# A change to a kernel

A Trainium2 kernel in raw Bass. Each change is traced through the code before it is run; then its result is given, and at the end why.

## The inputs

From the reference program:

~~~python
kernel_name = 'mk_early_fusion_d1_tok_img512_r4_7e329e'
~~~

The reference program's inputs, by name, type and shape:

~~~text
x: float32 [8, 1, 128, 128]
txt: float32 [8, 128, 128]
L0_tok_W1_w: float32 [128, 256]
L0_tok_W1_b: float32 [128]
L0_tok_W1_sw: float32 [128, 256]
L0_tok_W1_sb: float32 [128]
L0_tok_W2_w: float32 [128, 256]
L0_tok_W2_b: float32 [128]
L0_tok_W2_sw: float32 [128, 256]
L0_tok_W2_sb: float32 [128]
L0_tok_W3_w: float32 [128, 128]
L0_tok_W3_b: float32 [128]
L0_tok_eps_in1: float32 [256]
L0_tok_eps_out1: float32 [128]
L0_tok_eps_in2: float32 [256]
L0_tok_eps_out2: float32 [128]
L0_attn_Wq: float32 [128, 256]
L0_attn_bq: float32 [256]
L0_attn_Wk: float32 [128, 256]
L0_attn_bk: float32 [256]
L0_attn_Wv: float32 [128, 128]
L0_attn_bv: float32 [128]
L0_ffn_gate_w: float32 [8, 128]
L0_ffn_w1: float32 [8, 512, 128]
L0_ffn_w2: float32 [8, 128, 512]
L0_ffn_w3: float32 [8, 512, 128]
L0_ffn_sw1: float32 [512, 128]
L0_ffn_sw2: float32 [128, 512]
~~~

## The kernel

This version passes the check below. Parts that the changes do not touch are left out, as marked.

~~~python
import math
import numpy as np
import concourse.bass as bass
from concourse import mybir
from contextlib import ExitStack
B, IMG_SIDE, PATCH = 8, 128, 16
SIDE = IMG_SIDE // PATCH
N_IMG, N_TXT = SIDE * SIDE, 128
SEQ = N_IMG + N_TXT
D = 128
T = B * SEQ // 128
PAIRS = B // 2
TJ = 3
PT = TJ * 128
HEADS, DH = 8, 16
HS = 2 * HEADS
HSC = 8
LAM = 0.5
KC = PATCH * PATCH // 128
E, I = 8, 512
IC = I // 128
SLOT_TILES = (B * SEQ + E * 127) // 128
EPS = 1e-5
NPART = 3
Q_PARTS = (0, 1, 2, 0, 1, 0)
K_PARTS = (2, 1, 0, 1, 0, 0)
Q_COPIES = ((48, 0, 32), (80, 0, 16))
K_COPIES = ((48, 16, 32), (80, 32, 16))
SROWS = 16 * len(K_PARTS)
SHALF = SEQ - 128
W_COLS = dict(wq=2 * D, wk=2 * D, wv=D, w3=D, sw1=I, sw2=IC * D, gate=E)
C_COLS = dict(ident=128, tri=128, ones=128, pe=128, tile_no=SLOT_TILES, prio=E, token=T)
XW = D + 1
HB = XW + D
NSEP = 3
T_EARLY, T_POOL = 9, 12
NO_TOKEN = 4096.0
GROUPS = (slice(0, 2 * N_IMG), slice(2 * N_IMG, 4 * N_IMG), slice(4 * N_IMG, B * N_IMG))
REST = slice(2 * N_IMG, B * N_IMG)
LN_FIRST, LN_TEXT, LN_LAST = (3, 4, 5), (6, 8, 9, 11), (7, 10)
N_COLS = dict(ei1=KC, ei2=KC, eo1=1, eo2=1, b1=1, sb1=1, b2=1, sb2=1, bq=2, bk=2)
def columns(cols):
    at, out = 0, {}
    for name, n in cols.items():
        out[name] = slice(at, at + n)
        at += n
    return out, at
def build_kernel(nc, xT, txt, wn, npack, rows, wpack, cpack, w13, w2, out):
    F32, BF16 = mybir.dt.float32, mybir.dt.bfloat16
    I32, U32 = mybir.dt.int32, mybir.dt.uint32
    ALU, ACT, AX = mybir.AluOpType, mybir.ActivationFunctionType, mybir.AxisListType
    WC, WN = columns(W_COLS)
    CC, CN = columns(C_COLS)
    NC_, NN = columns(N_COLS)
    hx_dram = nc.dram_tensor("hx_scratch", [B * SEQ + 1, XW], F32, kind="Internal").ap()
    hb_dram = nc.dram_tensor("hb_scratch", [B * SEQ + 1, HB], F32, kind="Internal").ap()
    ctx = ExitStack()
    with ctx:
        def sb(name, shape, dt=F32):
            return ctx.enter_context(nc.sbuf_tensor(name, shape, dt))
        def sem(name):
            return ctx.enter_context(nc.semaphore(name))
        bank = [ctx.enter_context(nc.psum_tensor(f"bank{i}", [128, 512], F32)) for i in range(8)]
        NST = 3
        SF = HS * PT // 2
        stacks = sb("stacks", [128, 2 * NST * 2 * SF], BF16)
        words = stacks[:, :].bitcast(F32)
        free_q = words[:, 4 * SF:5 * SF]
        free_k = words[:, 5 * SF:6 * SF]
        WSET = 2 * SF
        assert E * 2 * I + E * IC * D == 2 * WSET and 6 * 2 * I == WSET
        w13_sb = words[:, WSET:WSET + E * 2 * I].rearrange("p (e m i) -> p e m i", e=E, m=2)
        w2_sb = words[:, WSET + E * 2 * I:3 * WSET].rearrange("p (e c d) -> p e c d", e=E, c=IC)
        x_sb = free_k[:, 0:1024].rearrange("p (c t) -> p c t", c=KC)
        wn_sb = free_k[:, 1024:2048].rearrange("p (m c n) -> p m c n", m=4, c=KC)
        np_sb = sb("np_sb", [128, NN])
        rows_sb = sb("rows_sb", [128, 2, 128])
        wp_sb = sb("wp_sb", [128, WN])
        c_sb = sb("c_sb", [128, CN])
        def W(name):
            return wp_sb[:, WC[name]]
        def C(name):
            return c_sb[:, CC[name]]
        def N(name):
            return np_sb[:, NC_[name]]
        ident = C("ident")
        noise = sb("noise", [128, 6])
        nz_abs, nz_y, nz_u = [sb(f"nz{i}", [128, 6]) for i in range(3)]
        diag = sb("diag", [128, 2, 128])
        wq_s = sb("wq_s", [128, 2 * D])
        hv = sb("hv", [128, T])
        wt = free_k[:, 2048:2304].rearrange("p (c n) -> p c n", c=KC)
        w1n = free_k[:, 2304:2560].rearrange("p (c n) -> p c n", c=KC)
        w2n = free_k[:, 2560:2816].rearrange("p (c n) -> p c n", c=KC)
        bn_ = sb("bn_", [128, 2])
        bq4 = sb("bq4", [128, 2])
        peb = sb("peb", [128, 128])
        g_sb = free_q[:, 0:512]
# ... lines 99 to 112 left out
        NF = 4
        NW = 3
# ... lines 115 to 126 left out
        GH = TJ * HEADS // 2
        p_ring = sb("p_ring", [128, 2, GH, 2, SEQ])
# ... lines 129 to 161 left out
        def carve(where, *shape):
            space, at = spaces[where]
            n = math.prod(shape)
            spaces[where][1] += n
            v = space[:, at:at + n]
            names = "abc"[:len(shape)]
            return v.rearrange(f"p ({' '.join(names)}) -> p {' '.join(names)}", **dict(zip(names, shape)))
        a_sh = carve("stack", 3, IC, 512)
        xs = carve("exp", SLOT_TILES, HB)
        x_first = carve("exp", NSEP, HB)
        NXT = 3
        xsT = carve("exp", NXT, D)
        sA = carve("exp", 2, I)
        gT = carve("exp", 2, I)
        NY = 4
        y_sb = carve("exp", NY, D)
        AHEAD = 6
# ... lines 179 to 221 left out
        id_done, out_id, base_st = sem("id_done"), sem("out_id"), sem("base_st")
        based = [sem(f"based{i}") for i in range(NSEP)]
        stored = [sem(f"stored{i}") for i in range(NY)]
        INIT = 3
        CASTS = 3
        STACK_DMAS = len(Q_COPIES) + len(K_COPIES)
        def proj_items(p):
            return [("proj", p, n) for n in range(5)]
# ... lines 230 to 239 left out
        LAST_OUT = (0, 2, 1)
        misc_order += [("out", PAIRS - 1, j) for j in range(TJ)] + [("hnT", 0, 3)]
        misc_no = {item: n for n, item in enumerate(misc_order)}
        SH_BANKS = (0, 2, 3, 4, 5)
        last_bank = 6 + misc_no[("hnT", 0, 3)] % 2
        SY_BANKS = (13 - last_bank, last_bank, 0)
        UP_BANKS, XT_BANK, Y_BANKS, RANK_BANK = ((2, 3), (4, 5)), 1, (6, 7), 1
        TURN_HEADS = (3, 4, 7)
        OUT_HEADS = (2, 2, 3)
        def av_head(half):
            return 2 if half == 2 * PAIRS - 2 else 4 * (half % 2) + 3
        def mbank(item):
            return bank[6 + misc_no[item] % 2]
        def evacuated(item):
            kind, p, n = item
            if kind == "proj":
                return (f_done, 4 * (p - 1) + n + 1) if n < 4 else (v_done, p + 1)
            if kind == "hnT":
                return hnT_done, copies(PAIRS + n)
            return (mx_evac, 2 * p + n + 1) if kind == "max" else (out_read, TJ * p + n + 1)
        ORDER = (0, 2, 1)
        def batches(j):
            return {0: [(0, 128, 0)], 1: [(0, SHALF, 0), (SHALF, 128 - SHALF, 1)], 2: [(0, 128, 1)]}[j]
        def copies(n):
            return n + 2
# ... lines 265 to 277 left out
            def ones_rows(b):
                v = k_st[b][SROWS:SROWS + NPART, :, :].rearrange("p g t -> p (g t)").rearrange("p (a c) -> p a c", c=128)
                o = ones_b[SROWS:SROWS + NPART, :].rearrange("p (a c) -> p a c", a=1).to_broadcast([NPART, HS * PT // 128, 128])
                sp.dma_start(v, o).then_inc(ones_done, 16)
# ... lines 282 to 300 left out
            def copy_blocks(p, ch):
                b = p % NST
                sp.wait_ge(part_ld[b][ch], 16 * 2 * NPART * (p // NST + 1))
                for st, copies in ((q_st[b], Q_COPIES), (k_st[b], K_COPIES)):
                    for to, at, n in copies:
                        sp.dma_start(st[to:to + n, HSC * ch:HSC * (ch + 1), :], st[at:at + n, HSC * ch:HSC * (ch + 1), :]).then_inc(stack_ld[b][ch], 16)
# ... lines 307 to 328 left out
            def load_down(e):
                sp.dma_start(w2_sb[:, e:e + 2, :, :], w2[e:e + 2, :, :, :].rearrange("e p c d -> p e c d")).then_inc(w_ld, 16)
            hx_v = hx_dram[1:B * SEQ + 1, :].rearrange("(t p) x -> p t x", p=128)
            hb_v = hb_dram[1:B * SEQ + 1, :].rearrange("(t p) x -> p t x", p=128)
            for e in range(0, E, 2):
                sp.wait_ge(st_ready, TJ * HEADS * 3 + 6 + 3 * (e // 2))
                load_down(e)
            for a, b in ((0, 6), (6, 9), (9, 12)):
                sp.wait_ge(hn_ready, 2 * TJ + b)
                sp.dma_start(hx_v[:, a:b, :], hn[:, a:b, :]).then_inc(rows_st, 16)
                sp.dma_start(hb_v[:, a:b, 0:XW], hn[:, a:b, :]).then_inc(rows_st, 16)
            for tc in range(3):
                sp.wait_ge(sh_add, tc + 1)
                sp.dma_start(hb_v[:, 4 * tc:4 * tc + 4, XW:HB], h[:, 4 * tc:4 * tc + 4, :]).then_inc(base_st, 16)
        @block.gpsimd
        def _(pool):
            steps = [0]
            def link(ins):
                steps[0] += 1
                ins.then_inc(pool_step, 1)
                pool.wait_ge(pool_step, steps[0])
            pool.memset(vaug[:, :, :, DH + 1:32], 0.0).then_inc(init_done, 1)
            pool.memset(vaug[:, :, :, DH:DH + 1], 1.0).then_inc(init_done, 1)
            pool.memset(one8[:, :], 1.0).then_inc(init_done, 1)
            link(pool.memset(empty[:, :], 0.0))
            pool.memset(empty[:, D:XW], NO_TOKEN).then_inc(zero_done, 1)
            pool.wait_ge(zero_done, 1)
            def split(r):
                pool.wait_ge(f_done, r - 3)
                pool.wait_ge(hi_done, r - 3)
                f, pr = f_ring[:, r % NF, :], parts[:, r % NF, :, :]
                link(pool.tensor_tensor(r1[:, :], f, pr[:, 0, :], ALU.subtract))
                link(pool.tensor_scalar(pr[:, 1, :], r1[:, :], 1.0, 0.0, ALU.mult, ALU.add))
                pool.tensor_tensor(pr[:, 2, :], r1[:, :], pr[:, 1, :], ALU.subtract).then_inc(split_done[r % NF], 1)
                pool.wait_ge(split_done[r % NF], r // NF + 1)
            pool.wait_ge(ld_c, 16)
            for dst, name in ((ident_b, "ident"), (tri_b, "tri"), (ones_b, "ones")):
                pool.tensor_copy(dst[:, :], C(name)).then_inc(cast_done, 1)
            pool.wait_ge(init_done, INIT)
            pool.wait_ge(cast_done, CASTS)
            for r in (2, 3):
                f, pr = f_ring[:, r, :], parts[:, r, :, :]
                pool.wait_ge(r1_done, r + 1)
                pool.tensor_scalar(pr[:, 1, :], f, 1.0, 0.0, ALU.mult, ALU.add).then_inc(mid1_done, 1)
                pool.wait_ge(mid1_done, r - 1)
                pool.tensor_tensor(pr[:, 2, :], f, pr[:, 1, :], ALU.subtract).then_inc(split_done[r], 1)
                pool.wait_ge(split_done[r], 1)
            for r in range(4, 4 * PAIRS):
                split(r)
            pool.wait_ge(lane_no_done, 1)
            for t in range(T_POOL):
                pool.wait_ge(lane_done, 1 if t < T_EARLY else 2)
                pool.tensor_scalar(lanes[:, t, :], lane_no[:, :], lane_f[:, t:t + 1], None, ALU.is_equal).then_inc(lanes_pool, 1)
            def gather(dst, src, t, done):
                pool.indirect_dma_start(out=dst, out_offset=None, in_=src, in_offset=bass.IndirectOffsetOnAxis(ap=id_u[:, t:t + 1], axis=0),
                                        bounds_check=B * SEQ, oob_is_err=False).then_inc(done, 16)
            def gather_rows(t):
                gather(xs[:, t, :], hb_dram, t, x_ld[t])
            pool.wait_ge(id_done, 1)
            pool.wait_ge(rows_st, 16 * 8)
            for t in range(NSEP):
                gather(xs[:, t, 0:XW], hx_dram, t, x_ld[t])
            pool.wait_ge(base_st, 16 * 3)
            for t in range(NSEP):
                gather(x_first[:, t, :], hb_dram, t, based[t])
                gather_rows(t + NSEP)
            for t in range(SLOT_TILES):
                pool.wait_ge(out_id, t + 1)
                pool.wait_ge(y_cp, t + 1)
                pool.indirect_dma_start(out=out, out_offset=bass.IndirectOffsetOnAxis(ap=out_u[:, t:t + 1], axis=0), in_=y_sb[:, t % NY, :], in_offset=None,
                                        bounds_check=B * SEQ - 1, oob_is_err=False).then_inc(stored[t % NY], 16)
                if t + AHEAD < SLOT_TILES:
                    gather_rows(t + AHEAD)
            for i in range(NY):
                pool.wait_ge(stored[i], 16 * len(range(i, SLOT_TILES, NY)))
        @block.scalar
        def _(act):
            act.dma_start(x_sb, xT).then_inc(ld_x, 16)
            act.dma_start(wp_sb[:, :], wpack).then_inc(ld_wp, 16)
            def exp_gate(i):
                c = (GROUPS[0], REST)[i]
                act.wait_ge(gm_done, i + 1)
                act.activation(ex[:, c], gm[:, c], ACT.Exp).then_inc(ex_done, 1)
            def gather_second(part):
                for m, st, order in ((0, q_st[0], Q_PARTS), (1, k_st[0], K_PARTS)):
                    if part < 2:
                        act.wait_ge((hi0_done, mid1_done)[part], (3, 1)[part] + m)
                    else:
                        act.wait_ge(split_done[2 + m], 1)
                    j = order.index(part)
                    act.dma_start(st[16 * j:16 * (j + 1), HSC:HS, :].rearrange("p g t -> p (g t)"), parts[:, 2 + m, part, :]).then_inc(part_ld[0][1], 16)
            def normalise(ts, k):
                act.wait_ge(lnb_done, k)
                for t in ts:
                    act.activation(hn[:, t, 0:D], h[:, t, :], ACT.Identity, bias=ln_b[:, t:t + 1], scale=rstd[:, t:t + 1]).then_inc(hn_act, 1)
            def copy_hnT(n):
                if n >= PAIRS:
                    act.wait_ge(misc_ready, misc_no[("hnT", 0, n - PAIRS)] + 1)
                else:
                    act.wait_ge(tr_done, copies(n))
                c = PT * (n % PAIRS)
                src = mbank(("hnT", 0, n - PAIRS)) if n >= PAIRS else bank[(5, 4)[n % 2]]
                act.activation(hnT[:, c:c + PT], src[:, 0:PT], ACT.Copy).then_inc(hnT_done, 1)
            def copy_hnT0_txt():
                act.wait_ge(tr_done, 1)
                act.activation(hnT[:, 0:PT].rearrange("p (j t) -> p j t", j=TJ)[:, 0:TJ:2, :], bank[7][:, 0:256].rearrange("p (j t) -> p j t", j=2), ACT.Copy)\
                    .then_inc(hnT_done, 1)
            def copy_hnT0_img():
                act.wait_ge(tr_done, 2)
                act.activation(hnT[:, 128:256], bank[4][:, 128:256], ACT.Copy).then_inc(hnT_done, 1)
            def bias_of(n):
                return N("bk")[:, n // 2:n // 2 + 1] if n % 2 else bq4[:, n // 2:n // 2 + 1]
            def hi0(n):
                act.wait_ge(misc0_ready, n + 1)
                act.activation(parts[:, n, 0, :], bank[PROJ0_BANKS[n]][:, 0:PT], ACT.Identity, bias=bias_of(n)).then_inc(hi0_done, 1)
            def mid0(n):
                act.wait_ge(r1_done, n + 1)
                act.activation(parts[:, n, 1, :], f_ring[:, n, :], ACT.Copy).then_inc(mid0_done, 1)
            def evac_proj(p, n):
                r = 4 * p + n
                item = ("proj", p, n)
                act.wait_ge(misc_ready, misc_no[item] + 1)
                act.wait_ge(part_ld[(p - 1) % NST][n // 2], 16 * 2 * NPART * ((p - 1) // NST + 1))
                for dst, done in ((parts[:, r % NF, 0, :], hi_done), (f_ring[:, r % NF, :], f_done)):
                    act.activation(dst, mbank(item)[:, 0:PT], ACT.Identity, bias=bias_of(n)).then_inc(done, 1)
            def evac_max(p, ch):
                item = ("max", p, ch)
                act.wait_ge(misc_ready, misc_no[item] + 1)
                if p >= 1:
# ... lines 458 to 464 left out
            def exp(p, hd, i):
                g = TJ * (HEADS * p + hd) + i
                act.wait_ge(st_ready, g + 1)
                half = g // GH
                if half >= 2:
                    act.wait_ge(av_done, 3 * (half - 1))
                act.activation(p_ring[:, half % 2, TJ * (hd % 4) + ORDER[i], :, :], bank[2 + g % 2][:, 0:2 * SEQ].rearrange("p (s q) -> p s q", s=2),
                               ACT.Exp).then_inc(exp_done, 1)
            def evac_av(half, bb):
                act.wait_ge(av_done, 3 * (half + 1))
                if half >= 2 and half % 2 == 0 and bb == 0:
                    act.wait_ge(misc_ready, misc_no[("out", half // 2 - 1, TJ - 1)] + 1)
                act.activation(oT[:, half % 2, :, SEQ * bb:SEQ * (bb + 1)],
                               bank[4 + bb][:, 0:2 * SEQ].rearrange("p (s q) -> p s q", s=2), ACT.Copy).then_inc(av_free[bb], 1)
            exp_gate(0)
            act.wait_ge(ld_wp, 16)
            act.activation(wq_s[:, :], W("wq"), ACT.Copy, scale=DH ** -0.5).then_inc(wq_done, 1)
            copy_hnT0_txt()
            copy_hnT0_img()
            act.wait_ge(bq_done, 1)
            hi0(0)
            hi0(1)
            mid0(0)
            mid0(1)
            hi0(2)
            hi0(3)
            exp_gate(1)
            for part in range(NPART):
                gather_second(part)
            normalise(LN_TEXT, 1)
            copy_hnT(1)
            for n in range(4):
                evac_proj(1, n)
            normalise(LN_LAST, 2)
            evac_max(0, 0)
            copy_hnT(2)
            copy_hnT(3)
            for p in range(PAIRS):
                for hd in range(HEADS):
                    half = 2 * p + hd // 4
                    exp(p, hd, 0)
                    if hd in (1, 2) and p + 2 < PAIRS:
                        evac_proj(p + 2, 2 * hd - 1)
                    if hd == av_head(half) and half >= 1:
                        evac_av(half - 1, 0)
                    exp(p, hd, 1)
                    if hd == 1:
                        evac_max(p, 1)
                    if hd == av_head(half) and half >= 1:
                        evac_av(half - 1, 1)
                    exp(p, hd, 2)
                    if hd in (0, 1) and p + 2 < PAIRS:
                        evac_proj(p + 2, 2 * hd)
                    if hd == 5 and p + 1 < PAIRS:
                        evac_max(p + 1, 0)
                    if hd in TURN_HEADS and p == PAIRS - 1:
                        copy_hnT(PAIRS + TURN_HEADS.index(hd))
            evac_av(2 * PAIRS - 1, 0)
            evac_av(2 * PAIRS - 1, 1)
            def gelu(k):
                act.wait_ge(sh_mm, k + 1)
                tc, ic = divmod(k, IC)
                act.activation(a_sh[:, tc, ic, :], bank[SH_BANKS[k % 5]][:, :], ACT.Gelu).then_inc(sh_act, 1)
            for k in range(6):
                gelu(k)
            copy_hnT(PAIRS + 3)
            for k in range(6, 3 * IC):
                gelu(k)
            def silu(t):
                act.wait_ge(up_a, t + 1)
                if t >= 2:
                    act.wait_ge(gated, t - 1)
                act.activation(sA[:, t % 2, :], bank[UP_BANKS[0][t % 2]][:, :], ACT.Silu).then_inc(silu_done, 1)
            def take_weights(t):
                if t >= NW:
                    act.wait_ge(up_b, t - NW + 1)
                e = act.value_load(et_i[0:1, t:t + 1], min_val=0, max_val=E - 1)
                act.activation(w13_now[t % NW].rearrange("p m i -> p (m i)"), w13_sb[:, bass.ds(e, 1), :, :].rearrange("p a m i -> p (a m i)"), ACT.Copy)\
                    .then_inc(w_cp, 1)
            act.wait_ge(w_ld, 16 * 12)
            act.wait_ge(et_done, 1)
            take_weights(0)
            take_weights(1)
            for t in range(SLOT_TILES):
                silu(t)
                if t + 2 < SLOT_TILES:
                    take_weights(t + 2)
        @block.vector
        def _(dve):
            steps = [0]
            def link(ins):
                steps[0] += 1
                ins.then_inc(dve_step, 1)
                dve.wait_ge(dve_step, steps[0])
            def rsqrt_steps(y, v, u):
                yield dve.tensor_scalar(y.bitcast(I32), v.bitcast(I32), -0.5, float(0x5F3759DF), ALU.mult, ALU.add)
                for _ in range(3):
                    yield dve.tensor_tensor(u, v, y, ALU.mult)
                    yield dve.scalar_tensor_tensor(u, u, -0.5, y, ALU.mult, ALU.mult)
                    yield dve.scalar_tensor_tensor(y, u, 1.5, y, ALU.add, ALU.mult)
            def rsqrt(y, v, u):
                for ins in rsqrt_steps(y, v, u):
                    link(ins)
            link(dve.memset(mv[:, :, :], 1.0))
            dve.wait_ge(ld_np, 16)
            eps = np_sb[:, 0:6]
            link(dve.tensor_scalar(nz_abs[:, :].bitcast(U32), eps.bitcast(U32), 0x7FFFFFFF, None, ALU.bitwise_and))
            rsqrt(nz_y[:, :], nz_abs[:, :], nz_u[:, :])
            link(dve.tensor_tensor(noise[:, :], eps, nz_y[:, :], ALU.mult))
            dve.wait_ge(ld_c, 16)
            for m in range(2):
                dve.tensor_scalar(diag[:, m, :], ident, noise[:, 4 + m:5 + m], None, ALU.mult).then_inc(diag_done, 1)
            hj = h[:, :, :].rearrange("p (a j) d -> p a j d", j=TJ)
            def ln_stats(ts):
                for t in ts:
                    ins = dve.bn_stats(stats[:, t, :], h[:, t, :])
                link(ins)
                for t in ts:
                    ins = dve.bn_aggr(mv[:, t, :], stats[:, t, :])
                link(ins)
            def ln_rstd(sl):
                link(dve.tensor_scalar(ve[:, sl], mv[:, sl, 1], EPS, None, ALU.add))
                rsqrt(rstd[:, sl], ve[:, sl], ln_u[:, sl])
            def ln_bias(sl):
                dve.scalar_tensor_tensor(ln_b[:, sl], mv[:, sl, 0], -1.0, rstd[:, sl], ALU.mult, ALU.mult).then_inc(lnb_done, 1)
            def ln_apply(ts):
                for t in ts:
                    dve.tensor_scalar(hn[:, t, 0:D], h[:, t, :], mv[:, t, 0:1], rstd[:, t:t + 1], ALU.subtract, ALU.mult)\
                        .then_inc(hn_ready, 1)
            dve.wait_ge(ld_wn, 16)
# ... lines 595 to 607 left out
            def gate_in(i):
                c = (GROUPS[0], REST)[i]
                n = c.stop - c.start
                dve.wait_ge(tok_mm, 2 * i + 1)
                dve.tensor_scalar(gm[:, c], bank[2 * i][:, 0:n], bn_[:, 0:1], 20.0, ALU.add, ALU.min).then_inc(gm_done, 1)
            def tok_bank(i, m):
                at = GROUPS[i].start - (REST.start if i else 0)
                return bank[2 * (i > 0) + m][:, at:at + GROUPS[i].stop - GROUPS[i].start]
            def inner_in(i):
                c = GROUPS[i]
                dve.wait_ge(tok_mm, 4 if i else 2)
                link(dve.tensor_scalar(inner[:, c], tok_bank(i, 1), bn_[:, 1:2], None, ALU.add))
            def mish_a(i):
                c = GROUPS[i]
                dve.wait_ge(ex_done, 2 if i else 1)
                link(dve.scalar_tensor_tensor(mu[:, c], ex[:, c], 2.0, ex[:, c], ALU.add, ALU.mult))
                link(dve.tensor_scalar(mr[:, c], mu[:, c], 2.0, None, ALU.add))
                dve.scalar_tensor_tensor(inner[:, c], tok_bank(i, 0), bn_[:, 0:1], inner[:, c], ALU.add, ALU.mult)
            def mish_b(i):
                c = GROUPS[i]
                link(dve.reciprocal(ex[:, c], mr[:, c]))
                link(dve.tensor_tensor(mu[:, c], mu[:, c], ex[:, c], ALU.mult))
                dve.tensor_tensor(g_sb[:, c], mu[:, c], inner[:, c], ALU.mult).then_inc(act_done, 1)
            def image_tokens(i):
                a0, n = ((0, 1), (1, 1), (2, PAIRS - 2))[i]
                dve.wait_ge(h_mm, i + 1)
                pb = peb[:, :].rearrange("p (a d) -> p a d", a=1).to_broadcast([128, n, D])
                src = bank[4] if i == 0 else bank[5]
                at = D * (i == 2)
                link(dve.tensor_tensor(hj[:, a0:a0 + n, 1, :], src[:, at:at + n * D].rearrange("p (a d) -> p a d", a=n), pb, ALU.add))
            def bias_of(n):
                return N("bk")[:, n // 2:n // 2 + 1] if n % 2 else bq4[:, n // 2:n // 2 + 1]
            def rest0(n):
                dve.wait_ge(hi0_done, n + 1)
                dve.scalar_tensor_tensor(f_ring[:, n, :], bank[PROJ0_BANKS[n]][:, 0:PT], bias_of(n), parts[:, n, 0, :], ALU.add, ALU.subtract)\
                    .then_inc(r1_done, 1)
            def low0(n):
                dve.wait_ge(mid0_done, n + 1)
                dve.wait_ge(r1_done, n + 1)
                dve.tensor_tensor(parts[:, n, 2, :], f_ring[:, n, :], parts[:, n, 1, :], ALU.subtract).then_inc(split_done[n], 1)
            def take_v(p):
                item = ("proj", p, 4)
                dve.wait_ge(misc_ready, misc_no[item] + 1)
                bv = rows_sb[:, 1:2, :].rearrange("p a (h d) -> p a h d", d=DH).to_broadcast([128, TJ, HEADS, DH])
                dve.tensor_tensor(vaug[:, TJ * p:TJ * (p + 1), :, 0:DH], mbank(item)[:, 0:PT].rearrange("p (j h d) -> p j h d", j=TJ, d=DH),
                                  bv, ALU.add).then_inc(v_done, 1)
# ... lines 654 to 672 left out
            def out_tile(p, n):
                item = ("out", p, n)
                j = LAST_OUT[n] if p == PAIRS - 1 else n
                dve.wait_ge(misc_ready, misc_no[item] + 1)
                v = mbank(item)[:, :].rearrange("p (a c) -> p a c", c=32)
                link(dve.reciprocal(rs[:, j, :], v[:, :, DH]))
                dve.tensor_tensor(o1[:, j, :, :], v[:, :, 0:DH], rs[:, j, :].rearrange("p (a c) -> p a c", c=1).to_broadcast([128, HS, DH]), ALU.mult)\
                    .then_inc(out_read, 1)
# ... lines 681 to 688 left out
            def out_join(p):
                for _ in join_steps(p):
                    pass
            def choose(i):
                dve.wait_ge(lg_mm, i + 1)
                sl = (slice(0, T_EARLY), slice(T_EARLY, T))[i]
                n = sl.stop - sl.start
                def wide(ap):
                    return ap.rearrange("p (t a) -> p t a", a=1).to_broadcast([128, n, E])
                lgv = bank[RANK_BANK][:, E * sl.start:E * sl.stop].rearrange("p (t e) -> p t e", e=E)
                prio = C("prio").rearrange("p (a e) -> p a e", a=1).to_broadcast([128, n, E])
                link(dve.tensor_reduce(mxl[:, sl], lgv, AX.X, ALU.max))
                link(dve.tensor_tensor(oh[:, sl, :], lgv, wide(mxl[:, sl]), ALU.is_ge))
                link(dve.tensor_tensor(oh[:, sl, :], oh[:, sl, :], prio, ALU.mult))
                link(dve.tensor_reduce(mxl[:, sl], oh[:, sl, :], AX.X, ALU.max))
                link(dve.tensor_tensor(oh[:, sl, :], oh[:, sl, :], wide(mxl[:, sl]), ALU.is_equal))
                dve.tensor_copy(oh_b[:, sl, :], oh[:, sl, :]).then_inc(oh_done, 1)
            def lane_of(i):
                dve.wait_ge(rank_mm, i + 1)
                sl = (slice(0, T_EARLY), slice(T_EARLY, T))[i]
                rankv = bank[RANK_BANK][:, 128 + E * sl.start:128 + E * sl.stop].rearrange("p (t e) -> p t e", e=E)
                link(dve.tensor_tensor(lg[:, sl, :], rankv, oh[:, sl, :], ALU.mult))
                link(dve.tensor_reduce(rk[:, sl], lg[:, sl, :], AX.X, ALU.add))
                link(dve.tensor_copy(rk_i[:, sl], rk[:, sl]))
                link(dve.tensor_scalar(rk_i[:, sl], rk_i[:, sl], 7, None, ALU.arith_shift_right))
                link(dve.tensor_copy(hi_f[:, sl], rk_i[:, sl]))
                dve.scalar_tensor_tensor(lane_f[:, sl], hi_f[:, sl], -128.0, rk[:, sl], ALU.mult, ALU.add).then_inc(lane_done, 1)
# ... lines 716 to 724 left out
            def ln_scale(t0, t1):
                ln_rstd(slice(t0, t1))
                ln_apply(range(t0, t1))
# ... lines 728 to 740 left out
            dve.wait_ge(ld_rows, 16)
            link(dve.tensor_tensor(peb[:, :], C("pe"), rows_sb[:, 0, :], ALU.add))
            image_tokens(0)
            ln_stats((1,))
            ln_rstd(slice(1, 2))
            ln_apply((1,))
            gate_in(1)
            rest0(0)
            rest0(1)
            low0(0)
            low0(1)
            rest0(2)
            rest0(3)
            inner_in(1)
            mish_a(1)
            mish_b(1)
            dve.wait_ge(ld_txt[1], 32)
            ln_stats((3, 5) + LN_TEXT)
            image_tokens(1)
            ln_stats((4,))
            ln_rstd(slice(TJ, T))
            ln_apply(LN_FIRST)
            ln_bias(slice(TJ, T))
            take_v(0)
            inner_in(2)
            mish_a(2)
            mish_b(2)
            for a in range(TJ * HEADS):
                if a == GH:
                    image_tokens(2)
                    ln_stats(LN_LAST)
                    ln_rstd(slice(7, 11, 3))
                    ln_bias(slice(7, 11, 3))
                if a == GH + 1:
                    take_v(1)
                row_max(0, a // TJ, a % TJ)
                if (a + 1) % GH == 0:
                    split_max(0, a // GH)
            for p in range(PAIRS):
                for hd in range(HEADS):
                    if p + 1 < PAIRS:
                        for i in range(TJ):
                            row_max(p + 1, hd, i)
                        if hd % 4 == 3:
                            split_max(p + 1, hd // 4)
                    if hd == 2 and p + 2 < PAIRS:
                        take_v(p + 2)
                    if p == 2 and hd == 0:
                        joining = join_steps(0)
                    if p == 2 and hd in (1, 2, 3):
                        next(joining)
                    if p == PAIRS - 1 and hd == 0:
                        out_join(1)
                    if hd == 0 and p == PAIRS - 1:
                        token_ids()
                        ln_scale(0, 6)
                    if hd >= 5 and 1 <= p < PAIRS - 1:
                        out_tile(p - 1, hd - 5)
            for j in range(TJ):
                out_tile(PAIRS - 2, j)
            out_join(PAIRS - 2)
            ln_scale(6, 9)
            choose(0)
            lane_of(0)
            for j in range(TJ):
                out_tile(PAIRS - 1, j)
            out_join(PAIRS - 1)
            ln_scale(9, 12)
            choose(1)
            lane_of(1)
            def over_tiles(ap):
                return ap.rearrange("p (a e) -> p a e", a=1).to_broadcast([128, T, E])
            link(dve.tensor_reduce(cnt[:, :], bank[RANK_BANK][:, 256:256 + T * E].rearrange("p (t e) -> p e t", e=E), AX.X, ALU.add))
            link(dve.tensor_scalar(cnt_i[:, :], cnt[:, :], 127.0, None, ALU.add))
            link(dve.tensor_scalar(cnt_i[:, :], cnt_i[:, :], 7, None, ALU.arith_shift_right))
            link(dve.tensor_copy(tiles_e[:, :], cnt_i[:, :]))
            link(dve.tensor_tensor_scan(incl[:, :], one8[:, :], tiles_e[:, :], 0.0, ALU.mult, ALU.add))
            link(dve.tensor_tensor(base[:, :], incl[:, :], tiles_e[:, :], ALU.subtract))
            link(dve.tensor_tensor(lg[:, :, :], over_tiles(base[:, :]), oh[:, :, :], ALU.mult))
            link(dve.tensor_reduce(tile_f[:, :], lg[:, :, :], AX.X, ALU.add))
            link(dve.tensor_tensor(tile_f[:, :], tile_f[:, :], hi_f[:, :], ALU.add))
            link(dve.tensor_tensor(tile_oh[:, :, :], C("tile_no").rearrange("p (a n) -> p a n", a=1).to_broadcast([128, T, SLOT_TILES]),
                                   tile_f[:, :].rearrange("p (t a) -> p t a", a=1).to_broadcast([128, T, SLOT_TILES]), ALU.is_equal))
            dve.tensor_tensor(tile_v[:, :, :, :], tile_oh[:, :, :].rearrange("p t (a n) -> p t a n", a=1).to_broadcast([128, T, 2, SLOT_TILES]),
                              vals[:, :, :].rearrange("p t (v a) -> p t v a", a=1).to_broadcast([128, T, 2, SLOT_TILES]), ALU.mult).then_inc(tile_done, 1)
            dve.wait_ge(lane_done, 2)
            for t in range(T_POOL, T):
                dve.tensor_scalar(lanes[:, t, :], lane_no[:, :], lane_f[:, t:t + 1], None, ALU.is_equal).then_inc(lanes_dve, 1)
            link(dve.tensor_tensor(cmp[:, :, :], incl[:, :].rearrange("p (a e) -> p a e", a=1).to_broadcast([128, SLOT_TILES, E]),
                                   C("tile_no").rearrange("p (t a) -> p t a", a=1).to_broadcast([128, SLOT_TILES, E]), ALU.is_le))
            link(dve.tensor_reduce(et_f[:, :], cmp[:, :, :], AX.X, ALU.add))
            link(dve.tensor_scalar(et_f[:, :], et_f[:, :], E - 1.0, None, ALU.min))
            dve.tensor_copy(et_i[:, :], et_f[:, :]).then_inc(et_done, 1)
            def add_shared(tc):
                dve.wait_ge(sh_y, tc + 1)
                hv4 = h[:, 4 * tc:4 * tc + 4, :].rearrange("p t d -> p (t d)")
                dve.tensor_tensor(hv4, bank[SY_BANKS[tc]][:, :], hv4, ALU.add).then_inc(sh_add, 1)
            dve.wait_ge(inv_mm, 1)
            inv = bank[RANK_BANK][:, 384:384 + 2 * SLOT_TILES]
            link(dve.tensor_copy(id_lo[:, :], inv[:, 0:SLOT_TILES]))
            dve.tensor_tensor(id_u[:, :], inv[:, SLOT_TILES:2 * SLOT_TILES], id_lo[:, :], ALU.add).then_inc(id_done, 1)
            for tc in range(3):
                add_shared(tc)
            def take_x(t):
                dve.wait_ge(x_tr, t + 1)
                if t >= NXT:
                    dve.wait_ge(up_b, t - NXT + 1)
                dve.tensor_copy(xsT[:, t % NXT, :], bank[XT_BANK][:, 0:D]).then_inc(x_cp, 1)
                dve.wait_ge(x_ld[t], 16)
                dve.tensor_copy(out_u[:, t:t + 1], xs[:, t, D:XW]).then_inc(out_id, 1)
            def gate(t):
                dve.wait_ge(up_b, t + 1)
                dve.wait_ge(silu_done, t + 1)
                if t >= 2:
                    dve.wait_ge(y_mm, t - 1)
                dve.tensor_tensor(gT[:, t % 2, :], bank[UP_BANKS[1][t % 2]][:, :], sA[:, t % 2, :], ALU.mult).then_inc(gated, 1)
            def add_base(t):
                dve.wait_ge(y_mm, t + 1)
                if t < NSEP:
                    dve.wait_ge(based[t], 16)
                if t >= NY:
                    dve.wait_ge(stored[t % NY], 16 * (t // NY))
                dve.tensor_tensor(y_sb[:, t % NY, :], bank[Y_BANKS[t % 2]][:, 0:D], (x_first if t < NSEP else xs)[:, t, XW:HB], ALU.add).then_inc(y_cp, 1)
            take_x(0)
            take_x(1)
            for t in range(SLOT_TILES):
                if t + 2 < SLOT_TILES:
                    take_x(t + 2)
                if t + 1 == SLOT_TILES:
                    add_base(t - 1)
                gate(t)
                if 1 <= t < SLOT_TILES - 1:
                    add_base(t - 1)
            add_base(SLOT_TILES - 1)
        @block.tensor
        def _(pe):
            pe.wait_ge(ld_c, 16)
            pe.wait_ge(diag_done, 2)
            for m in range(2):
                ins = pe.matmul(bank[6][:, 128 * m:128 * (m + 1)], C("ones"), diag[:, m, :], start=True, stop=True)
            ins.then_inc(eo_mm, 1)
            def gates(i, m):
                c = (GROUPS[0], REST)[i]
                n = c.stop - c.start
                pe.wait_ge(ld_x, 16)
                pe.wait_ge(noisy, m + 1)
                for kc in range(KC):
                    ins = pe.matmul(bank[2 * i + m][:, 0:n], (w1n, w2n)[m][:, kc, :], x_sb[:, kc, c], start=(kc == 0), stop=(kc == KC - 1))
                ins.then_inc(tok_mm, 1)
            def image_tokens(i):
                pe.wait_ge(act_done, i + 1)
                pe.wait_ge(ld_wp, 16)
                for a in ((0,), (1,), range(2, PAIRS))[i]:
                    dst = bank[5][:, D * (a - 1):D * a] if i else bank[4][:, 0:D]
                    ins = pe.matmul(dst, g_sb[:, 128 * a:128 * (a + 1)], W("w3"), start=True, stop=True)
                ins.then_inc(h_mm, 1)
            def transposes(n):
                if n == 1:
                    pe.wait_ge(hn_ready, 2 * TJ)
                    pe.wait_ge(hnT_done, 2)
                elif n < PAIRS:
                    pe.wait_ge(hn_act, len(LN_TEXT) + n - 1)
                else:
                    pe.wait_ge(hn_ready, TJ * (n - PAIRS + 3))
                if n == 3:
                    pe.wait_ge(hnT_done, copies(n - 2))
                if n >= PAIRS:
                    wait_bank(("hnT", 0, n - PAIRS))
                dst = mbank(("hnT", 0, n - PAIRS)) if n >= PAIRS else bank[(5, 4)[n % 2]]
                for i in range(TJ):
                    ins = pe.transpose(dst[:, 128 * i:128 * (i + 1)], hn[:, TJ * (n % PAIRS) + i, 0:D], ident)
                ins.then_inc(misc_ready if n >= PAIRS else tr_done, 1)
            def transposes0_txt():
                pe.wait_ge(hn_ready, 2)
                for i in range(2):
                    ins = pe.transpose(bank[7][:, 128 * i:128 * (i + 1)], hn[:, 2 * i, 0:D], ident)
                ins.then_inc(tr_done, 1)
            def transposes0_img():
                pe.wait_ge(hn_ready, 3)
                pe.transpose(bank[4][:, 128:256], hn[:, 1, 0:D], ident).then_inc(tr_done, 1)
            def weight_of(n):
                return (W("wk") if n % 2 else wq_s)[:, 128 * (n // 2):128 * (n // 2) + 128]
# ... lines 923 to 932 left out
            def wait_bank(item):
                n = misc_no[item]
                if n >= 2:
                    pe.wait_ge(*evacuated(misc_order[n - 2]))
                else:
                    pe.wait_ge(r1_done, n + 1)
# ... lines 939 to 990 left out
            def weigh(half, u):
                p, hg = divmod(half, 2)
                pe.wait_ge(exp_done, GH * (half + 1) - 2 + u)
                if u == 0:
                    pe.wait_ge(v_done, p + 1)
                    pe.wait_ge(init_done, INIT)
                    pe.wait_ge(hnT_done, copies(PAIRS - 1))
                if u < 2 and half >= 1:
                    pe.wait_ge(av_free[u], half)
                for a in range(4):
                    for bb in ((u,) if u < 2 else (0, 1)):
                        j, r0, rn = (2 * u, 0, 128) if u < 2 else (1, SHALF * bb, SHALF)
                        ins = pe.matmul(bank[4 + bb][32 * a:32 * a + 32, 0:2 * SEQ], vaug[r0:r0 + rn, TJ * p + j, 4 * hg + a, :],
                                        p_ring[r0:r0 + rn, half % 2, TJ * a + j, :, :].rearrange("p s q -> p (s q)"), start=(u < 2), stop=(u == 2))
                ins.then_inc(av_done, 1)
            def out_rows(p, n):
                j = LAST_OUT[n] if p == PAIRS - 1 else n
                for bb in ((0,), (0, 1), (1,))[j]:
                    pe.wait_ge(av_free[bb], 2 * (p + 1))
                item = ("out", p, n)
                wait_bank(item)
                for hg in range(2):
                    for s in range(2):
                        c = 128 * (2 * hg + s)
                        ins = pe.transpose(mbank(item)[:, c:c + 128], oT[:, hg, s, 128 * j:128 * (j + 1)], ident)
                ins.then_inc(misc_ready, 1)
            def lane_numbers():
                pe.wait_ge(s_max, TJ * HEADS * PAIRS)
                pe.matmul(bank[RANK_BANK][:, 384:512], ones_b[:, :], tri_b[:, :], start=True, stop=True).then_inc(lane_mm, 1)
            def logits(t0, t1):
                pe.wait_ge(hnT_done, copies(PAIRS + (t1 - 1) // TJ))
                for t in range(t0, t1):
                    ins = pe.matmul(bank[RANK_BANK][:, E * t:E * (t + 1)], hnT[:, 128 * t:128 * (t + 1)], W("gate"), start=True, stop=True)
                if t1 in (T_EARLY, T):
                    ins.then_inc(lg_mm, 1)
            def sh_hidden(k):
                tc, ic = divmod(k, IC)
                pe.wait_ge(hnT_done, copies(PAIRS + (4 * tc + 3) // TJ))
                if k == 0:
                    pe.wait_ge(s_max, TJ * HEADS * PAIRS)
                elif k < 3:
                    pe.wait_ge(exp_done, TJ * HEADS * PAIRS)
                elif k < 5:
                    pe.wait_ge(av_free[k - 3], 2 * PAIRS)
                else:
                    pe.wait_ge(sh_act, k - 4)
                pe.matmul(bank[SH_BANKS[k % 5]][:, :], W("sw1")[:, 128 * ic:128 * (ic + 1)], hnT[:, 512 * tc:512 * (tc + 1)], start=True, stop=True)\
                    .then_inc(sh_mm, 1)
            def ranks(i):
                pe.wait_ge(oh_done, i + 1)
                c0, c1 = ((0, E * T_EARLY), (E * T_EARLY, E * T))[i]
                rank = bank[RANK_BANK][:, 128:128 + T * E]
                ohv = oh_b[:, :, :].rearrange("p t e -> p (t e)")
                last = c1 // E - 1
                for u in range(last + 1):
                    a = max(c0, E * u)
                    ins = pe.matmul(rank[:, a:c1], (ones_b if u else tri_b)[:, :], ohv[:, a - E * u:c1 - E * u], start=(u == 0), stop=(u == last))
                if i == 1:
                    ins = pe.matmul(bank[RANK_BANK][:, 256:256 + T * E], ones_b[:, :], ohv, start=True, stop=True)
                ins.then_inc(rank_mm, 1)
            def inverse():
                pe.wait_ge(tile_done, 1)
                for t in range(T):
                    pe.wait_ge(*((lanes_pool, t + 1) if t < T_POOL else (lanes_dve, t - T_POOL + 1)))
                    ins = pe.matmul(bank[RANK_BANK][:, 384:384 + 2 * SLOT_TILES], lanes[:, t, :], tile_v[:, t, :, :].rearrange("p v n -> p (v n)"),
                                    start=(t == 0), stop=(t == T - 1))
                ins.then_inc(inv_mm, 1)
            def sh_out(tc):
                pe.wait_ge(sh_act, IC * (tc + 1))
                if tc == 0:
                    pe.wait_ge(out_read, TJ * PAIRS)
                elif tc == 1:
                    pe.wait_ge(hnT_done, copies(PAIRS + 3))
                else:
                    pe.wait_ge(sh_act, 3 * IC)
                for i in range(4):
                    for ic in range(IC):
                        ins = pe.matmul(bank[SY_BANKS[tc]][:, 128 * i:128 * (i + 1)], a_sh[:, tc, ic, 128 * i:128 * (i + 1)],
                                        W("sw2")[:, D * ic:D * (ic + 1)], start=(ic == 0), stop=(ic == IC - 1))
                ins.then_inc(sh_y, 1)
            gates(0, 0)
            gates(0, 1)
            gates(1, 0)
            image_tokens(0)
            transposes0_txt()
            for n in range(4):
                proj0(n, False)
            transposes0_img()
            for n in range(4):
                proj0(n, True)
            gates(1, 1)
            proj(0, 4)
            image_tokens(1)
            transposes(1)
            proj(1, 0)
            for g in range(TJ * HEADS):
                if g in (1, 3, 5, 8):
                    proj(1, (1, 3, 5, 8).index(g) + 1)
                if g == 4:
                    image_tokens(2)
                if g == GH + 3:
                    max_rows(0, 0)
                if g in (18, 21):
                    transposes((g - 12) // 3)
                score(0, g // TJ, g % TJ)
            for p in range(PAIRS):
                for hd in range(HEADS):
                    half = 2 * p + hd // 4
                    for i in range(TJ):
                        if p + 1 < PAIRS:
                            score(p + 1, hd, i)
                        score_t(p, hd, i)
                        if i == 0 and hd == 1:
                            max_rows(p, 1)
                        if i == 1:
                            if hd < 3 and p + 2 < PAIRS:
                                proj(p + 2, 2 * hd)
                            if hd == 5 and p + 1 < PAIRS:
                                max_rows(p + 1, 0)
                            if hd in TURN_HEADS and p == PAIRS - 1:
                                transposes(PAIRS + TURN_HEADS.index(hd))
                    last = p == PAIRS - 1
                    if half >= 1 and hd % 4 < 3 and not (last and hd < 4):
                        weigh(half - 1, hd % 4)
                    if last and hd < 2:
                        for u in ((0,), (1, 2))[hd]:
                            weigh(half - 1, u)
                    if hd < 2 and p + 2 < PAIRS:
                        proj(p + 2, 2 * hd + 1)
                    for n in range(TJ if p >= 1 else 0):
                        if hd == (OUT_HEADS[n] if last else 4 + n):
                            out_rows(p - 1, n)
                    if last and hd == 0:
                        lane_numbers()
                    if last and hd == 5:
                        sh_hidden(0)
            logits(0, T_EARLY)
            for u in range(3):
                weigh(2 * PAIRS - 1, u)
            ranks(0)
            sh_hidden(1)
            for n in range(TJ):
                out_rows(PAIRS - 1, n)
            for k in range(2, 6):
                sh_hidden(k)
            transposes(PAIRS + 3)
            sh_hidden(6)
            pe.wait_ge(lane_done, 1)
            logits(T_EARLY, T)
            sh_hidden(7)
            sh_hidden(8)
            ranks(1)
            for k in (9, 10, 11):
                sh_hidden(k)
            sh_out(0)
            inverse()
            sh_out(1)
            sh_out(2)
            def turn_x(t):
                pe.wait_ge(x_ld[t], 16)
                if t >= 1:
                    pe.wait_ge(x_cp, t)
                else:
                    pe.wait_ge(id_done, 1)
                pe.transpose(bank[XT_BANK][:, 0:D], xs[:, t, 0:D], ident).then_inc(x_tr, 1)
            def expert_of(t):
                return pe.value_load(et_i[0:1, t:t + 1], min_val=0, max_val=E - 1)
            def up(t, m):
                pe.wait_ge(x_cp, t + 1)
                pe.wait_ge(w_cp, t + 1)
                if m == 0 and t >= 2:
                    pe.wait_ge(silu_done, t - 1)
                if m == 1 and t >= 2:
                    pe.wait_ge(gated, t - 1)
                for c in range(IC):
                    ins = pe.matmul(bank[UP_BANKS[m][t % 2]][:, 128 * c:128 * (c + 1)], w13_now[t % NW][:, m, 128 * c:128 * (c + 1)],
                                    xsT[:, t % NXT, :], start=True, stop=True)
                ins.then_inc(up_b if m else up_a, 1)
            def down(t, e):
                pe.wait_ge(gated, t + 1)
                if t >= 2:
                    pe.wait_ge(y_cp, t - 1)
                elif t == 0:
                    pe.wait_ge(sh_add, 2)
                for c in range(IC):
                    ins = pe.matmul(bank[Y_BANKS[t % 2]][:, 0:D], gT[:, t % 2, 128 * c:128 * (c + 1)],
                                    w2_sb[:, bass.ds(e, 1), c, :].rearrange("p a d -> p (a d)"), start=(c == 0), stop=(c == IC - 1))
                ins.then_inc(y_mm, 1)
            pe.wait_ge(sh_act, 3 * IC)
            pe.wait_ge(w_ld, 16 * 12)
            pe.wait_ge(et_done, 1)
            e, prev = expert_of(0), None
            turn_x(0)
            turn_x(1)
            for t in range(SLOT_TILES):
                up(t, 0)
                if t + 2 < SLOT_TILES:
                    turn_x(t + 2)
                last = t + 1 == SLOT_TILES
                if last:
                    down(t - 1, prev)
                up(t, 1)
                nxt = None if last else expert_of(t + 1)
                if t >= 1 and not last:
                    down(t - 1, prev)
                e, prev = nxt, e
            down(SLOT_TILES - 1, prev)
def layouts(inputs):
    a = {k: np.ascontiguousarray(v) for k, v in inputs.items()}
    g = lambda n: a["L0_" + n]
    f32 = np.float32
    x = a["x"].reshape(B, SIDE, PATCH, SIDE, PATCH).transpose(2, 4, 0, 1, 3).reshape(KC, 128, B * N_IMG).transpose(1, 0, 2)
    wn = np.stack([g("tok_" + n).T.reshape(KC, 128, 128).transpose(1, 0, 2) for n in ("W1_w", "W1_sw", "W2_w", "W2_sw")], axis=1)
    def heads(w):
        return w.reshape(-1, 2, HSC, DH).transpose(0, 1, 3, 2).reshape(-1, 2 * D)
    col = lambda v: v.reshape(-1, 128).T
    n = dict(ei1=col(g("tok_eps_in1")), ei2=col(g("tok_eps_in2")), eo1=col(g("tok_eps_out1")), eo2=col(g("tok_eps_out2")),
# ... lines 1208 to 1211 left out
    w = dict(wq=heads(g("attn_Wq")), wk=heads(g("attn_Wk")), wv=g("attn_Wv"), w3=g("tok_W3_w").T, sw1=g("ffn_sw1").T,
             sw2=g("ffn_sw2").T.reshape(IC, 128, D).transpose(1, 0, 2).reshape(128, IC * D), gate=g("ffn_gate_w").T)
    wpack = np.concatenate([w[k] for k in W_COLS], axis=1)
    w13 = np.stack([g("ffn_w1").transpose(0, 2, 1), g("ffn_w3").transpose(0, 2, 1)], axis=2)
    w2 = g("ffn_w2").transpose(0, 2, 1).reshape(E, IC, 128, D).transpose(0, 2, 1, 3)
    pos = np.arange(N_IMG, dtype=f32)[:, None]
    div = np.exp(np.arange(0, D, 2, dtype=f32) * f32(-math.log(10000.0) / D))
    ang = pos * div
    pe = np.stack([np.sin(ang), np.cos(ang)], axis=-1).reshape(N_IMG, D).astype(f32)
    c = dict(token=np.arange(B * SEQ, dtype=f32).reshape(T, 128).T, ident=np.eye(128, dtype=f32), tri=np.triu(np.ones((128, 128), f32), 1), ones=np.ones((128, 128), f32),
             pe=np.concatenate([pe, pe]), tile_no=np.tile(np.arange(SLOT_TILES, dtype=f32), (128, 1)),
             prio=np.tile(np.arange(E, 0, -1).astype(f32), (128, 1)))
# ... lines 1224 to 1226 left out
def kernel(**inputs):
# ... lines 1228 to 1231 left out
    for name, a in layouts(inputs).items():
        arrays[f"in_{name}_dram"] = a
        args.append(nc.dram_tensor(f"in_{name}_dram", a.shape, mybir.dt.from_np(a.dtype), kind="ExternalInput").ap())
    o = nc.dram_tensor("out_dram", (B * SEQ, D), mybir.dt.float32, kind="ExternalOutput").ap()
# ... lines 1236 to 1239 left out
~~~

## The check

Each version is built for the chip and then run in the instruction-level simulator with its race detector on. The run must end, and the outputs must be finite and agree with the reference within bounds. A version can fail by a data race, a semaphore race, a deadlock, NaN or inf, wrong values, a read of memory that it has not written, or a refusal by the build. The simulator fills memory that was never written with NaN and refuses most reads of bytes that still belong to an earlier tile. The race detector takes semaphore waits and drains, with what follows from them, as order. Queue order serves between TensorE's matmuls and transposes, except in the row-tile case below; on another engine it does not order a compute instruction's write after an earlier compute instruction's read, whatever the distance. It also counts as data races, when nothing orders them, two engines on one PSUM bank and 32-partition quadrant, reads included; two matmuls from different row tiles of one tiling mode into one bank and quadrant; and two Pool instructions in which different Q7 cores both read or both write the same 16 partitions, the cores being counted from each operand's start partition. A wait on an engine's compute instruction covers its earlier compute instructions. Most reads of SBUF or PSUM bytes last written under another tensor's name are refused, padding included.

## Change 1, to the kernel above

~~~diff
--- before.py
+++ after.py
@@ -32,7 +32,7 @@
 C_COLS = dict(ident=128, tri=128, ones=128, pe=128, tile_no=SLOT_TILES, prio=E, token=T)
 XW = D + 1
 HB = XW + D
-NSEP = 3
+NSEP = 4
 T_EARLY, T_POOL = 9, 12
 NO_TOKEN = 4096.0
 GROUPS = (slice(0, 2 * N_IMG), slice(2 * N_IMG, 4 * N_IMG), slice(4 * N_IMG, B * N_IMG))
@@ -525,10 +525,10 @@
                 act.wait_ge(sh_mm, k + 1)
                 tc, ic = divmod(k, IC)
                 act.activation(a_sh[:, tc, ic, :], bank[SH_BANKS[k % 5]][:, :], ACT.Gelu).then_inc(sh_act, 1)
-            for k in range(6):
+            for k in range(7):
                 gelu(k)
             copy_hnT(PAIRS + 3)
-            for k in range(6, 3 * IC):
+            for k in range(7, 3 * IC):
                 gelu(k)
             def silu(t):
                 act.wait_ge(up_a, t + 1)
@@ -801,11 +801,11 @@
             out_join(PAIRS - 2)
             ln_scale(6, 9)
             choose(0)
-            lane_of(0)
             for j in range(TJ):
                 out_tile(PAIRS - 1, j)
             out_join(PAIRS - 1)
             ln_scale(9, 12)
+            lane_of(0)
             choose(1)
             lane_of(1)
             def over_tiles(ap):
@@ -835,12 +835,13 @@
                 dve.wait_ge(sh_y, tc + 1)
                 hv4 = h[:, 4 * tc:4 * tc + 4, :].rearrange("p t d -> p (t d)")
                 dve.tensor_tensor(hv4, bank[SY_BANKS[tc]][:, :], hv4, ALU.add).then_inc(sh_add, 1)
+            add_shared(0)
             dve.wait_ge(inv_mm, 1)
             inv = bank[RANK_BANK][:, 384:384 + 2 * SLOT_TILES]
             link(dve.tensor_copy(id_lo[:, :], inv[:, 0:SLOT_TILES]))
             dve.tensor_tensor(id_u[:, :], inv[:, SLOT_TILES:2 * SLOT_TILES], id_lo[:, :], ALU.add).then_inc(id_done, 1)
-            for tc in range(3):
-                add_shared(tc)
+            add_shared(1)
+            add_shared(2)
             def take_x(t):
                 dve.wait_ge(x_tr, t + 1)
                 if t >= NXT:
@@ -1127,21 +1128,22 @@
             logits(0, T_EARLY)
             for u in range(3):
                 weigh(2 * PAIRS - 1, u)
-            ranks(0)
             sh_hidden(1)
             for n in range(TJ):
                 out_rows(PAIRS - 1, n)
-            for k in range(2, 6):
+            sh_hidden(2)
+            ranks(0)
+            for k in range(3, 7):
                 sh_hidden(k)
             transposes(PAIRS + 3)
-            sh_hidden(6)
+            sh_hidden(7)
             pe.wait_ge(lane_done, 1)
             logits(T_EARLY, T)
-            sh_hidden(7)
             sh_hidden(8)
+            sh_hidden(9)
             ranks(1)
-            for k in (9, 10, 11):
-                sh_hidden(k)
+            sh_hidden(10)
+            sh_hidden(11)
             sh_out(0)
             inverse()
             sh_out(1)
~~~

### Trace

1. The diff, in order.
 - `NSEP` 3→4: list `based`, carve `x_first`, the two Pool prefetch loops, and `add_base`'s choice of source.
 - ACT: `gelu(6)` moves before `copy_hnT(PAIRS + 3)` (`sh_act`, `hnT_done`).
 - DVE: `lane_of(0)` moves after `ln_scale(9, 12)` (`rank_mm`, `lane_done`, bank 1).
 - DVE: `add_shared(0)` moves before the `inv_mm` wait (`sh_y`, `sh_add`, `h`).
 - PE: `ranks(0)` moves after `sh_hidden(2)`, and `sh_hidden` 6, 7, 9 move earlier relative to the transposes, logits and ranks.

2. Space for `x_first`. `SLOT_TILES` = (1536 + 1016)//128 = 19 and HB = 257. The printed "exp" carves in floats: xs 4883, x_first 4·257 = 1028, xsT 384, sA 1024, gT 1024, y_sb 512, which is 8855. If "exp" is `p_ring` (2·12·2·192 = 9216), 361 floats remain. The definition of `spaces` and any later carves are left out, so the total is not closed; the printed part fits. `based` gains one semaphore.

3. Prefetch with NSEP = 4. The first loop is `gather(xs[:, t, 0:XW], hx_dram, t, x_ld[t])` for t = 0..3. The second loop runs `gather(x_first[:, t, :], hb_dram, t, based[t])` and `gather_rows(t + NSEP)`. By hand: t=0 gathers tile 4, t=1 tile 5, t=2 tile 6, t=3 tile 7. `x_first` slots 0..3 each get one gather, and `add_base(3)` waits on `based[3]`, which exists.

4. Does the main loop continue where the prefetch stopped? `AHEAD = 6` is unchanged, and the loop does `if t + AHEAD < SLOT_TILES: gather_rows(t + AHEAD)`. At t=0 it gathers tile 6, at t=1 tile 7, at t=2 tile 8, and at t=12 tile 18. Before the change the prefetch covered 3, 4, 5 and the loop began at 6, with no overlap. Now tiles 6 and 7 are gathered twice, each into the same `xs[:, 6, :]` or `xs[:, 7, :]` and each adding 16 to `x_ld[6]` or `x_ld[7]`.

5. Is the second gather of tile 6 ordered after the first? Between them Pool issues the tile 3 `x_first` gather and tile 7, then waits `out_id` ≥ 1 and `y_cp` ≥ 1 and issues the scatter of tile 0. `y_cp` 1 comes from `add_base(0)`, which waits `y_mm` 1 and `based[0]` 16. `out_id` 1 comes from `take_x(0)`, which waits `x_ld[0]` 16. Neither follows from `x_ld[6]` or from any wait on it by a prior step: `turn_x(6)` is issued at t=4 on PE, and `take_x(6)` at t=4 on DVE. The Trainium skill states that two DMAs, even on one queue and engine, are not ordered in their writes; the completion semaphore is what orders them. So two writes of the same SBUF bytes are unordered. That the bytes are the same values does not supply an order.

6. Readers of the duplicate. `turn_x(6)` does `pe.wait_ge(x_ld[t], 16)` then reads `xs[:, 6, 0:D]`. `take_x(6)` reads `xs[:, 6, D:XW]` after the same wait, and `add_base(6)` reads `xs[:, 6, XW:HB]`. The value 16 can be reached by the first gather alone, while the second still writes, or by a mixture of increments from both. So a write against a read is unordered too, and the wait on `x_ld[6]` is also a semaphore race. The increments run to 32 and nobody waits for 32. The second write is issued in loop trip 0, well before the wait on tile 6, so the overlapping writes come first.

7. Could ACT's new order hang? `gelu(6)` waits `sh_mm` 7; PE now issues `sh_hidden(6)` in `range(3, 7)`, before `transposes(PAIRS + 3)`. `sh_hidden(6)` waits `sh_act` ≥ 2 and `hnT_done` ≥ copies(6) = 8. `sh_hidden(7)` has tc=1, also 8, and `sh_act` ≥ 3. `sh_hidden(8)` waits `hnT_done` ≥ 9, given by `copy_hnT(7)`, and `sh_act` ≥ 4. `sh_hidden(11)` waits `sh_act` ≥ 7. No cycle: `copy_hnT(7)` needs only the transposes issued after `sh_hidden(6)`.

8. Does the moved `ranks(0)` deadlock with DVE? `ranks(0)` waits `oh_done` 1, from `choose(0)`, which needs `lg_mm` 1, issued earlier by `logits(0, T_EARLY)`. `out_rows(3, 2)` waits through `wait_bank` on `out_read` for out(3, 0); DVE reaches that `out_tile` after `choose(0)` without needing `ranks(0)`, as `lane_of(0)` now follows. `transposes(7)` waits `hn_ready` 18, given by `ln_scale(9, 12)`, ahead of `lane_of(0)`. PE then waits `lane_done` 1 after `ranks(0)` has been issued. The chain ends.

9. Bank 1 under the move. `choose(0)` reads columns 0:72 before `oh_done` 1; `ranks(0)` writes from 128 after it. `lane_of(0)` reads after `rank_mm` 1, and `logits(9, 12)` follows `lane_done` 1. `sh_hidden(1)` and `sh_hidden(2)` use banks 2 and 3 and keep their own `exp_done` wait, so losing the earlier `oh_done` wait ahead of them costs nothing there.

10. `add_shared(0)`. It waits `sh_y` 1 from `sh_out(0)`, which PE issues before `inverse()`. `inverse` needs `tile_done` and `lanes_dve`, which DVE produces before `add_shared(0)`. `down(0)` still waits `sh_add` 2. Both orders agree.

11. Weighing. The reorderings on PE, ACT and DVE close on their waits. The unclosed space sum is a lesser risk, since the printed carves would leave 361 floats. The certain fault is the mismatch between `NSEP = 4` (prefetch through tile 7) and `AHEAD = 6` (loop from tile 6): tiles 6 and 7 are loaded twice with no wait between. The first symptom to expect is the data race on `xs[:, 6, :]`; the semaphore race on `x_ld[6]` stands behind it. A fail by data race is forecast.

Verdict before the run: it fails with a data race (chance of passing: 4 in 100).

### Result

The version failed with a data race.

~~~text
RaceCondition: Single-core race (core 0)
WRITE(p_ring) without proper synchronization with prior op WRITE(p_ring) that updates x_ld6 to 16, but this WRITE only waited on x_ld6 >= 0. Both are SDMA packets (numbered per (queue, engine) ring, over the whole run, in the order their producers registered them): prior is packets on SWDGE queue 0 (qPoolDynamic) engines 0,1,2,3,4,5,6,7,8,9,10,11,12,13,14,15 (#9 on engine 0); current is packets on SWDGE queue 0 (qPoolDynamic) engines 0,1,2,3,4,5,6,7,8,9,10,11,12,13,14,15 (#13 on engine 0): same ring (engine 0), but no packet from #9 up to (not including) #13 carries DMB or WB, and a bit on the [cut]
Prior Instruction I-387 :  PL DMACopy out=[dt.float32@p_ring_set+1542:[[9216, 128], [1, 257]]] in=[dt.float32@hb_scratch_set:[[257, 1537], [1, 257]], dt.uint32@id_u_set+6:[[19, 128], [1, 1]], R[Pool_val_1536_385]] queue=qPoolDynamic mode=Copy oob_is_err=False cce_op=AluOpType.bypass single_packet=False ant_dge_precooked=False  update:S[x_ld6]+=16
Current Instruction I-401 :  PL DMACopy out=[dt.float32@p_ring_set+1542:[[9216, 128], [1, 257]]] in=[dt.float32@hb_scratch_set:[[257, 1537], [1, 257]], dt.uint32@id_u_set+6:[[19, 128], [1, 1]], R[Pool_val_1536_399]] queue=qPoolDynamic mode=Copy oob_is_err=False cce_op=AluOpType.bypass single_packet=False ant_dge_precooked=False  update:S[x_ld6]+=16
~~~

## Trying a fix

Steps 4 and 5 found this. The message's I-387 is the prefetch gather of tile 6 (offset 1542 = 6·257) and I-401 its repeat through `t + AHEAD`, both raising `x_ld6`. `AHEAD` must equal `2 * NSEP`, keeping four separate tiles; the message is cut.

~~~diff
--- before.py
+++ after.py
@@ -176,5 +176,5 @@
         NY = 4
         y_sb = carve("exp", NY, D)
-        AHEAD = 6
+        AHEAD = 2 * NSEP
         assert spaces["stack"][1] <= 2 * SF and spaces["exp"][1] <= 2 * GH * 2 * SEQ
         ld_x, ld_wn, ld_rows, ld_wp, ld_c, ld_np = [sem(f"ld_{n}") for n in ("x", "wn", "rows", "wp", "c", "np")]
~~~

The prefetch issues tiles 0 to 7 and the main loop then issues 8 to 18, so each tile is gathered into `xs` once and each `x_ld[t]` ends its row fill at 16. `xs` has a place for all 19 tiles, so the longer lead reuses no slot. The remaining risk is the left-out part of the space total and a fault in the reordering that the race hid; the waits traced for both close, so a pass is likely. Chance of passing: 90 in 100.

The patched version passed the check.

The pass confirms that one gather per tile ends the reported race, with the reordered waits intact in the simulator; the patched version was not run on a chip. The patch cures the fault, adds no wait and keeps the change whole. The steady loop now runs eight tiles ahead. "`AHEAD` must equal `2 * NSEP`" holds only while the prefetch stays as printed: bounding `gather_rows(t + NSEP)` at tile 5 is another place to mend.

## Why change 1 failed

The deciding rule is the Trainium skill's on DMA: two DMAs through one engine or queue are not ordered in their writes; only the completion semaphore orders them. Before the change 2·3 equalled `AHEAD`, so the prefetch ended just below the first tile of the main loop.

Both gathers carry the same finished rows, since `base_st` was awaited before either. Yet increments of two DMAs mixed on one semaphore can pass the wait for 16 before all bytes land, so a chip could read stale rows. No chip run of this kernel shows it.

The trace in hindsight. Steps 4 and 5 decided it, and they hold. Step 6's semaphore race on `x_ld[6]` was not reported, the run having stopped earlier; the patched version lacks it, since each tile is then gathered once.

Step 2 rested on left-out lines (`spaces`, any further carve). Its doubt is settled: the program was built and ran, and the patched version keeps `NSEP = 4`. Its pass also closes the reorderings of steps 7 to 10 for the simulator.

Step 10 is false in one detail: T and `T_POOL` are both 12, so `inverse()` never waits on `lanes_dve`, and DVE's `range(T_POOL, T)` loop is empty. It waits on `lanes_pool` from Pool, which needs `lane_done` 2, given by `lane_of(1)` ahead of `add_shared(0)`, so the step's conclusion stands.

To carry over. When a prefetch depth changes, list the tile numbers that the prologue loads and the first one that the steady loop loads: a constant such as `AHEAD` may silently have equalled twice the old depth, and an overlap with no wait for the first load before the second means two unordered DMA writes sharing one semaphore.
